# A change to a kernel

A Trainium2 kernel in raw Bass. Each change is traced through the code before it is run; then its result is given, and at the end why.

## The inputs

From the reference program:

~~~python
kernel_name = 'mk_recurrent_d1_jaxref_r4_34a3f0'
~~~

The reference program's inputs, by name, type and shape:

~~~text
L0_attn_x: float32 [4, 2048, 256]
L0_attn_Wq: float32 [256, 256]
L0_attn_bq: float32 [256]
L0_attn_Wk: float32 [256, 256]
L0_attn_bk: float32 [256]
L0_attn_Wv: float32 [256, 256]
L0_attn_bv: float32 [256]
L0_attn_gamma: float32 [1]
L0_ffn_w_gate: float32 [704, 256]
L0_ffn_w_up: float32 [704, 256]
L0_ffn_w_down: float32 [256, 704]
~~~

## The kernel

This version passes the check below. Parts that the changes do not touch are left out, as marked.

~~~python
from contextlib import ExitStack
import concourse.bass as bass
from concourse import mybir
from concourse.alu_op_type import AluOpType as ALU
ACT = mybir.ActivationFunctionType
AX = mybir.AxisListType
F32 = mybir.dt.float32
F16 = mybir.dt.float16
BF16 = mybir.dt.bfloat16
P = 128
D = 256
I = 704
BATCHES = 4
TOKENS = 2048
ROWS = BATCHES * TOKENS
PAIRS = ROWS // (2 * P)
PB = TOKENS // (2 * P)
# ... lines 18 to 22 left out
KD = D // P
NCH = 2 * I // P
LOCH = NCH // 2
# ... lines 26 to 34 stand in the diff
BIG = 2.0 ** 22
CUT = 1.5 * BIG
XSCALE = 256.0
# ... lines 38 to 40 left out
def build(nc, x, Wq, bq, Wk, bk, Wv, bv, gamma, w_gate, w_up, w_down, out):
    xf = x.rearrange("b c d -> (b c) d").rearrange("(u p j) d -> u p (j d)", p=P, j=2)
    of = out.rearrange("b c d -> (b c) d").rearrange("(u p j) d -> u p (j d)", p=P, j=2)
    with ExitStack() as ctx:
        def sb(name, shape, dt=F32):
            return ctx.enter_context(nc.sbuf_tensor(name, shape, dt))
# ... lines 47 to 50 left out
        GU = ps("GU", [P, 2, 2, 512])
        TR = ps("TR", [P, 2, 1024], F16)
        DS = ps("DS", [P, 512])
        G = ps("G", [P, 512])
        id16 = sb("id16", [P, P], F16)
# ... lines 56 to 62 stand in the diff
        wdT = sb("wdT", [P, NCH + LOCH + 1, D], F16)
        wqkv = sb("wqkv", [P, 2, KD, D])
        wqT = sb("wqT", [P, KD, D])
        wkT = sb("wkT", [P, KD, D])
# ... lines 67 to 81 left out
        xnT = sb("xnT", [P, RING, 2, 4, P], F16)
# ... lines 83 to 111 left out
        hs2 = sb("hs2", [P, 2, 2 * HB], F16)
        ht = sb("ht", [P, 6 * D])
        hT = sb("hT", [P, 6 * D])
        hg = sb("hg", [P, 6 * D], F16)
        hq = sb("hq", [P, 2, 2, 2 * I], F16)
        hqT = sb("hqT", [P, 2, NCH, P], F16)
# ... lines 118 to 123 stand in the diff
        nrm = sb("nrm", [P, 4])
        inv = sb("inv", [P, 4])
        tqrow = sb("tqrow", [1, D])
        wvk = sb("wvk", [P, KD, D + 2])
        raw = sb("raw", [P, KD, D])
# ... lines 129 to 150 left out
        spare = gring[:, :, :, :].rearrange("p a b c -> p (a b c)")[:, GUR * D:2 * GRING * D]
        w_t, w_T, w_g = ((a, b_, a) for a, b_ in ((ht, h[:, 1, :]), (hT, spare),
                                                  (hg, hqT[:, :, :, :].rearrange("p a b c -> p (a b c)"))))
        wn = xnat[:, RING - 9:RING, :, :].rearrange("p a b c -> p (a b c)")
# ... lines 155 to 158 left out
        names = """consts ones table w_in0 w_in1 w_in2 small_w x_in0 x_in1 stats aggr var_m var_e rstd nb_d xs_done xhi
            xlo xamax xss_d xrr_d xs1_d xs2_d xt_d xT_d xw_d xg_d xhiq xloq x_tr x_ev gu_d sil_d h_d ham_d
# ... lines 161 to 167 stand in the diff
        def wait(eng, name, value):
            if not (isinstance(value, int) and value <= 0):
                eng.wait_ge(S[name], value)
# ... lines 171 to 173 left out
        def ring(t, u, n):
            if isinstance(u, int):
                return t[:, u % n]
            k = t[:, bass.ds(u % n, 1)]
            dims = "b c" if len(t.shape) == 4 else "b c d"
            return k.rearrange(f"p a {dims} -> p (a b) {dims[2:]}")
        def rows(t, u):
            if isinstance(u, int):
                return t[u]
            return t[bass.ds(u.with_bounds(min_val=0, max_val=PAIRS - 1), 1)].rearrange("o p n -> p (o n)")
# ... lines 184 to 190 left out
            return ap.rearrange("p (n e) -> p n e", e=2)
        def spread(ap, blks):
# ... lines 193 to 202 stand in the diff
            return eng.snap(r, min_val=low, max_val=high)
        def drive(eng, iteration):
            for p in range(-LEADT, PB + 4):
                iteration(p, p % 2, 0, p - PB + 3)
            with eng.Fori(1, BATCHES - 1) as b:
                for i in range(4, PB + 4):
# ... lines 209 to 216 stand in the diff
                return on | dict(h=h_at is not None, e=p - LAGE < PAIRS, o=True)
            if isinstance(p, int):
                has = lambda u: 0 <= u < PAIRS
                return dict(xf=has(p + LEADA + 1), xa=has(p + LEADA), xb=has(p + LEADB), xt=has(p + LEADT), m=has(p), mb=has(p - 1),
                            h=has(p - LAGH), e=has(p - LAGE), o=has(p - LAGE - 1))
            return dict.fromkeys(("xf", "xa", "xb", "xt", "m", "mb", "h", "e", "o"), True)
        def at_end(p):
            return isinstance(p, int) and p - LAGE - 1 >= PAIRS - ENDS
# ... lines 225 to 231 stand in the diff
                out_.append((wraw[:, r0 * D:r1 * D], [paired(gun[q][:, r0 * D:r1 * D]) for q in range(2)], (r1 - r0) * XB))
            off = [0, 64]
# ... lines 234 to 237 left out
        def gate_up_copies(r):
            wview = wgu[:, :, :, :, :].rearrange("p q k m n -> p (q k) m n")
            tv = GU[:, r % 2, 0, :].rearrange("p (c n) -> p c n", c=4)
# ... lines 241 to 260 left out
        def _(sp):
# ... lines 262 to 286 left out
            def iteration(p, k, b=0, i=-1, tail=False, h_at=None):
                on = active(p, tail, h_at)
                if on["xf"]:
                    load_x(p + LEADA + 1, (k + LEADA + 1) % 2)
                if isinstance(p, int) and p == PAIRS - 1:
                    for name, value in (("xs_done", PAIRS), ("xlo", PAIRS), ("xt_d", PAIRS), ("xg_d", PAIRS)):
# ... lines 293 to 299 stand in the diff
                    wait(sp, "o_d", e + 1)
                    sp.dma_start(rows(of, e), end_row(p) if at_end(p) else o[:, 1 - k]).then_inc(S[f"out_d{1 - k}"], 16)
            drive(sp, iteration)
            sp.wait_ge(S["out_d0"], 8 * PAIRS)
            sp.wait_ge(S["out_d1"], 8 * PAIRS)
        @block.gpsimd
        def _(pool):
# ... lines 307 to 315 left out
            pool.wait_ge(S["ones"], 1)
# ... lines 317 to 331 left out
            def x_low(p, k):
                u, q = p + LEADA, (k + LEADA) % 2
                wait(pool, "xhi", u + 1)
                slot = ring(xnat, u, RING)
                g.tensor_tensor(slot[:, :, D:2 * D], xs[:, q], slot[:, :, 0:D], ALU.subtract).then_inc(S["xlo"], 1)
# ... lines 337 to 349 left out
            x_rstd(-2)
            w_divide(2)
# ... lines 352 to 357 stand in the diff
                    wait(pool, "gram_d", 2 * b + 2)
                if on["mb"]:
                    u, q = p - 1, (k + 1) % 2
                    wait(pool, "hrr_d", u + 1)
# ... lines 362 to 368 stand in the diff
                    x_low(p, k)
                    x_divide(p, k)
                if on["o"]:
                    e = p - LAGE - 1
                    wait(pool, "y_d", 2 * e + 2)
                    if at_end(p):
                        pool.wait_ge(S["xend_in"], 16 * ENDS)
                        g.tensor_tensor(end_row(p), y[:, 1 - k], end_row(p), ALU.add).then_inc(S["o_d"], 1)
                    else:
# ... lines 378 to 392 stand in the diff
        @block.scalar
        def _(act):
# ... lines 395 to 406 left out
            def attention_weights_out():
                for i, dst in enumerate((wqT, wkT)):
                    act.wait_ge(S["a_tr"], i + 1)
                    a.copy(dst[:, :, :], G[:, :].rearrange("p (k n) -> p k n", k=KD)).then_inc(S["a_ev"], 1)
                act.wait_ge(S["wvs_mm"], 1)
                a.copy(wvs[:, :], G[:, 0:D + 2]).then_inc(S["wvs_ev"], 1)
            def silu(p, j, c):
                n = 4 * p + 2 * j + c
                wait(act, "gu_d", n + 1)
                wait(act, "h_d", n - 1)
                if isinstance(n, int) and n == 0:
                    act.wait_ge(S["wkapd"], 1)
                a.activation(sil[:, c], GU[:, c, 0, 0:CH], ACT.Silu, scale=wkap[:, 0:1]).then_inc(S["sil_d"], 1)
            def hidden_out(p, j):
                n = 2 * (p - LAGH) + j
                wait(act, "down_d", n - 1)
                wait(act, "hA_tr", n + 1)
# ... lines 424 to 437 stand in the diff
                if e_on:
                    wait(act, "y_d", 2 * (p - LAGE))
                a.activation(ring(gring, u, GRING)[:, j], DS[:, 0:D], ACT.Silu,
                             scale=hun[:, (k - LAGH) % 2, j:j + 1]).then_inc(S["g_d"], 1)
            def x_abs(p, k):
                u = p + LEADB
                wait(act, "xt_d", u + 1)
# ... lines 445 to 450 left out
            def x_norm(p, k):
                u, q = p + LEADA, (k + LEADA) % 2
                wait(act, "nb_d", u + 1)
                wait(act, "xlo", u - 1)
# ... lines 455 to 463 left out
                a.copy(ring(xnat, u, RING)[:, :, 0:D], xs[:, q]).then_inc(S["xhi"], 1)
            act.wait_ge(S["consts"], 3)
            a.activation(sil[:, 0, 0:4], half[:, :], ACT.Silu).then_inc(S["table"], 1)
# ... lines 467 to 475 left out
            def down_out(p, j):
                for i, (n, c0, nc_) in down_slots(p, j):
                    act.wait_ge(S["w_tr"], GUR + i + 1)
                    a.copy(wdT[:, c0:c0 + nc_, n * P:(n + 1) * P],
                           TR[:, (i + j) % 2, 0:nc_ * P].rearrange("p (c m) -> p c m", m=P)).then_inc(S["w_ev"], 1)
            def iteration(p, k, b=0, i=-1, tail=False, h_at=None):
                on = active(p, tail, h_at)
                h_p = p if h_at is None else h_at
                if i == 3:
                    wait(act, "gram_d", 2 * b + 2)
                if on["xa"]:
                    x_norm(p, k)
                if on["m"]:
                    silu(p, 0, 0)
                down_out(p, 0)
                if on["h"]:
                    hidden_out(h_p, 0)
                if on["xb"]:
                    x_abs(p, k)
                if on["m"]:
                    silu(p, 0, 1)
# ... lines 497 to 503 stand in the diff
                    silu(p, 1, 0)
                down_out(p, 1)
                if on["h"]:
                    hidden_out(h_p, 1)
# ... lines 508 to 514 stand in the diff
        @block.vector
        def _(dve):
            v = nc.vector
            v.memset(ones32[:, :], 1.0).then_inc(S["ones"], 1)
            v.memset(lift[:, :], 0.0).then_inc(S["bpre"], 1)
            v.memset(Rx[:, :], 0.0).then_inc(S["bpre"], 1)
# ... lines 521 to 527 stand in the diff
            v.memset(lift[0:1, :], XSCALE).then_inc(S["bpre"], 1)
            v.memset(lift[32:33, :], XSCALE).then_inc(S["bpre"], 1)
            def x_front(p, k):
                u, q = p + LEADA, (k + LEADA) % 2
# ... lines 532 to 534 left out
            def x_var(p, part):
                u = p + LEADA
# ... lines 537 to 539 left out
                if part == 1:
# ... lines 541 to 543 left out
                    v.tensor_scalar(ve[:, :], mv[:, :, 1], EPS_LN, 1.0 / XSCALE ** 2, ALU.add, ALU.mult).then_inc(S["var_e"], 1)
            def x_scales(p, k, part):
                u, q = p + LEADA, (k + LEADA) % 2
                if part == 0:
                    wait(dve, "xs_done", u + 1)
                    v.tensor_reduce(xam[:, :], xs[:, q].rearrange("p j (b k) -> p (j b) k", b=XB), AX.X, ALU.max, apply_absolute_value=True).then_inc(S["xamax"], 1)
                if part == 1:
                    wait(dve, "xamax", u + 1)
                    v.tensor_scalar(xss[:, q], xam[:, :], TIE / 6.0, 1e-12 * XSCALE, ALU.mult, ALU.max).then_inc(S["xss_d"], 1)
# ... lines 553 to 560 left out
            def x_round(p, k, part):
                u, q = p + LEADB, (k + LEADB) % 2
                if part == 0:
                    wait(dve, "xT_d", u + 1)
                    v.scalar_tensor_tensor(xt[:, :], xT[:, :], CUT, xt[:, :], ALU.max, ALU.add).then_inc(S["xw_d"], 1)
# ... lines 566 to 575 left out
            def h_mul(p, k, j, c):
# ... lines 577 to 580 left out
                v.scalar_tensor_tensor(h[:, k, (2 * j + c) * CH:(2 * j + c + 1) * CH], GU[:, c, 1, 0:CH], wkap[:, 0:1],
                                       sil[:, c], ALU.mult, ALU.mult).then_inc(S["h_d"], 1)
            def h_scales(p, k, part):
                u, q = p, k
                if part == 0:
                    wait(dve, "h_d", 4 * u + 4)
# ... lines 587 to 594 left out
            def h_parts(p, k, part):
                u, q = p - 1, (k + 1) % 2
                if part == 0:
                    v.tensor_reduce(hmx[:, :], hss[:, :].rearrange("p (j b) -> p j b", j=2), AX.X, ALU.max).then_inc(S["hmx_d"], 1)
                if part == 1:
                    wait(dve, "hmx_d", u + 1)
                    v.reciprocal(hbe[:, :], hmx[:, :]).then_inc(S["hbe_d"], 1)
                    wait(dve, "g_d", 2 * (u - 1))
# ... lines 603 to 613 left out
            def h_round(p, k, part):
                u, q = p - 1, (k + 1) % 2
                if part == 0:
                    wait(dve, "hT_d", u + 1)
                    v.scalar_tensor_tensor(ht[:, 0:2 * I], hT[:, 0:2 * I], CUT, ht[:, 0:2 * I], ALU.max, ALU.add).then_inc(S["hw_d"], 1)
# ... lines 619 to 629 left out
            def e_mul(p, k, j, m_on):
                e = p - LAGE
                n = 2 * e + j
                wait(dve, "s_d", n + 1)
                wait(dve, "g_d", n + 1)
                if j == 0:
                    wait(dve, "o_d", e - 1)
                v.scalar_tensor_tensor(y[:, k, j * D:(j + 1) * D], s_bank(k, j, m_on), unm[:, 0:1],
                                       ring(gring, e, GRING)[:, j], ALU.mult, ALU.mult).then_inc(S["y_d"], 1)
            def answer(b, step):
                down = 1.0 / XSCALE ** 2
                if step in ("gram0", "gram1"):
                    m = int(step == "gram1")
                    wait(dve, "gram_d", 2 * b + m + 1)
                    v.tensor_scalar(HLs[:, m], G[:, D:2 * D], down, None, ALU.mult).then_inc(S["gram_e1"], 1)
                    wait(dve, "gram_e1", 2 * b + m + 1)
                    if m:
                        v.tensor_copy(As[:, 1, 0:P], HLs[:, 1, 0:P])
# ... lines 648 to 655 stand in the diff
                if step in ("t1q", "t1k"):
                    i, t1 = (0, t1q) if step == "t1q" else (1, t1k)
                    wait(dve, "t1_mm", 2 * b + i + 1)
                    for m in range(KD):
                        last = v.scalar_tensor_tensor(t1[:, m], bbc[:, i], scol[:, m:m + 1], G[:, m * D:(m + 1) * D],
                                                      ALU.mult, ALU.add)
                    last.then_inc(S["t1_ev"], 1)
                if step == "cols":
                    wait(dve, "col_mm", b + 1)
                    v.tensor_tensor(tcol[:, :], G[:, 0:4], bcolc[:, :], ALU.add).then_inc(S["tcol_d"], 1)
                    v.tensor_tensor(tqrow[:, :], G[0:1, D:2 * D], cbq[:, :], ALU.add).then_inc(S["row_ev"], 1)
                    wait(dve, "tcol_d", b + 1)
                    v.tensor_tensor(nrm[:, :], tcol[:, :], bcol[:, :], ALU.mult).then_inc(S["nrm1"], 1)
                if step == "norms":
                    wait(dve, "norm_mm", b + 1)
                    wait(dve, "nrm1", b + 1)
                    v.tensor_tensor(nrm[:, :], G[:, 0:4], nrm[:, :], ALU.add).then_inc(S["nrm2"], 1)
# ... lines 673 to 677 left out
                if step == "raw":
                    wait(dve, "raw_mm", b + 1)
                    v.tensor_copy(raw[:, :, :], G[:, :].rearrange("p (k n) -> p k n", k=KD)).then_inc(S["raw_ev"], 1)
                cs = css[:, :].rearrange("p (n c) -> p n c", c=2)
                if step == "tailor":
# ... lines 683 to 685 left out
                    v.tensor_copy(css[:, :], G[:, 0:4]).then_inc(S["cs_ev"], 1)
                    wait(dve, "cs_ev", b + 1)
                    v.scalar_tensor_tensor(den[:, :], tcol[:, 0:2], EPS_SUM, cs[:, :, 1], ALU.mult, ALU.add).then_inc(S["den1"], 1)
# ... lines 689 to 691 left out
                    v.tensor_scalar(den[:, :], den[:, :], float(D), None, ALU.add).then_inc(S["den3"], 1)
# ... lines 693 to 699 left out
                    for i in range(2):
                        v.scalar_tensor_tensor(mt[:, i, i * P:(i + 1) * P], wvs[:, i * P:(i + 1) * P], gt[:, i:i + 1], id32[:, :],
                                               ALU.mult, ALU.add).then_inc(S["tmp_d"], 1)
# ... lines 703 to 705 left out
                if step == "product":
# ... lines 707 to 710 left out
                    for i in range(2):
                        v.scalar_tensor_tensor(mt[:, i, 0:D], G[:, i * D:(i + 1) * D], gi[:, i:i + 1], mt[:, i, 0:D],
                                               ALU.mult, ALU.add).then_inc(S["mt_d"], 1)
                        v.scalar_tensor_tensor(mt[:, i, D:D + 1], cs[:, i, 0:1], gi[:, i:i + 1], rt[:, i:i + 1],
# ... lines 715 to 721 stand in the diff
                    wait(dve, "kap1", 2 * b + 2)
# ... lines 723 to 725 left out
                    gm = G[:, :].rearrange("p (k n) -> p k n", k=KD)
# ... lines 727 to 733 stand in the diff
                    v.scalar_tensor_tensor(Rx[32:33, :], G[0:1, 0:D], kap[0:1, 0:1], Rx[0:1, :], ALU.mult,
                                           ALU.subtract).then_inc(S["mats"], 1)
            def w_scales(z):
# ... lines 737 to 739 left out
                v.tensor_reduce(wam[:, own], src.rearrange("p (b k) -> p b k", k=BLK),
                                AX.X, ALU.max, apply_absolute_value=True).then_inc(S["wamax"], 1)
# ... lines 742 to 745 left out
            def w_largest():
                for m, own in enumerate((slice(0, GUR * XB), slice(192, 192 + 4 * CB))):
                    v.tensor_reduce(wmax[:, m:m + 1], wam[:, own], AX.X, ALU.max).then_inc(S["wmaxd"], 1)
            def w_parts():
# ... lines 750 to 752 left out
                v.tensor_scalar(wkap[:, 0:1], wbeta[:, 0:1], 1.0 / (XSCALE * TIE * TIE), None, ALU.mult).then_inc(S["wkapd"], 1)
# ... lines 754 to 764 left out
            def w_round(z):
# ... lines 766 to 768 left out
                v.scalar_tensor_tensor(w_t[z][:, 0:n], w_T[z][:, 0:n], CUT, w_t[z][:, 0:n], ALU.max, ALU.add).then_inc(S["wwd"], 1)
# ... lines 770 to 825 left out
            dve.wait_ge(S["bpre"], 8)
# ... lines 827 to 836 stand in the diff
                if on["xf"]:
                    x_front(p + 1, 1 - k)
                if on["xa"]:
                    x_scales(p, k, 0)
                if on["xf"]:
                    wait(dve, "stats", 2 * (p + LEADA + 1) + 2)
# ... lines 843 to 850 left out
                attention(0, 1)
# ... lines 852 to 857 left out
                if on["mb"]:
                    h_parts(p, k, 3)
                if on["xf"]:
# ... lines 861 to 866 stand in the diff
                    h_parts(p, k, 4)
# ... lines 868 to 871 left out
                if on["mb"]:
                    h_round(p, k, 0)
                if on["m"]:
                    h_mul(p, k, 1, 0)
                if on["xb"]:
                    x_round(p, k, 2)
                if on["mb"]:
                    h_round(p, k, 1)
                attention(1, 0)
# ... lines 881 to 884 left out
                attention(1, 1)
                if on["mb"]:
                    h_round(p, k, 3)
                if on["m"]:
                    h_scales(p, k, 0)
                if on["e"]:
                    e_mul(p, k, 1, on["m"])
                attention(1, 2)
                if on["m"]:
                    h_scales(p, k, 1)
                    h_scales(p, k, 2)
            drive(dve, iteration)
        @block.tensor
# ... lines 898 to 904 stand in the diff
                if i:
                    pe.wait_ge(S["a_ev"], i)
                for k in range(KD):
                    for n in range(KD):
                        last = t.transpose(G[:, k * D + n * P:k * D + (n + 1) * P], wqkv[:, i, n, k * P:(k + 1) * P], id32[:, :])
                last.then_inc(S["a_tr"], 1)
            pe.wait_ge(S["a_ev"], 2)
            for m in range(KD):
                last = t.matmul(G[:, 0:D + 2], ones32[:, :], wvx[:, m], start=(m == 0), stop=(m == KD - 1))
# ... lines 914 to 929 left out
            def down_transposes(p, j):
                for i, (n, c0, nc_) in down_slots(p, j):
# ... lines 932 to 934 left out
                    pe.wait_ge(S["x_ev"], 2 * (p + LEADT) + j)
# ... lines 936 to 939 left out
            def hidden_transposes(p, k, j, c, x_on):
# ... lines 941 to 946 left out
                if (j, c) == (0, 0):
                    if isinstance(u, int) and u == 0:
                        pe.wait_ge(S["x_ev"], 2 * (LAGH + LEADT) - 1)
                    else:
                        wait(pe, "hB_ev", 2 * u)
                if (j, c) == (0, 1):
                    if isinstance(u, int) and u + LAGH + LEADT > PAIRS:
                        wait(pe, "hA_ev", 2 * u)
                    else:
                        wait(pe, "x_ev", 2 * (u + LAGH + LEADT))
                if (j, c) == (1, 0):
                    wait(pe, "hB_ev", 2 * u + 1)
                if (j, c) == (1, 1):
                    if x_on:
                        wait(pe, "x_ev", 2 * (u + LAGH + LEADT) + 1)
# ... lines 962 to 967 left out
            def row_transposes(p, k, j, h_on):
                u, q = p + LEADT, (k + LEADT) % 2
                if j == 0:
                    wait(pe, "xhiq", u + 1)
                    wait(pe, "xloq", u + 1)
                    wait(pe, "xlo", u + 1)
                wait(pe, "x_ev", 2 * u - 1 + j)
                if h_on:
                    wait(pe, "hA_ev", 2 * (p - LAGH) + 1 + j)
# ... lines 977 to 986 left out
            def gate_up(p, k, j, c):
                n = 4 * p + 2 * j + c
                if c == 0:
                    wait(pe, "x_ev", 2 * p + 1 + j)
                wait(pe, "h_d", n - 1)
                terms = [(0, 0), (1, 0), (1, 1)]
                for i, (a_, b_) in enumerate(terms):
                    for kc in range(KD):
                        for m in range(2):
                            last = t.matmul(GU[:, c, m, 0:CH], xqT[:, k, j, 2 * a_ + kc], wgu[:, b_, kc, 2 * m + c],
                                            start=(i == 0 and kc == 0), stop=(i == 2 and kc == KD - 1))
                last.then_inc(S["gu_d"], 1)
            def down_product(p, k, j):
                n = 2 * (p - LAGH) + j
                wait(pe, "hA_ev", n + 1)
                wait(pe, "hB_ev", n + 1)
                wait(pe, "g_d", n)
                for z in range(NCH):
                    t.matmul(DS[:, 0:D], hqT[:, j, z], wdT[:, z], start=(z == 0), stop=False)
# ... lines 1006 to 1012 stand in the diff
                if m_on or (isinstance(p, int) and p == PAIRS):
                    wait(pe, "y_d", n)
                else:
# ... lines 1016 to 1060 stand in the diff
                    for k in range(KD):
                        for c in range(KD):
                            from_ = As if (k, c) == (1, 0) else HLs
                            last = t.transpose(G[:, k * D + c * P:k * D + (c + 1) * P], from_[:, c, k * P:(k + 1) * P], id32[:, :])
                    last.then_inc(S["lh_tr"], 1)
                if step in ("t1q", "t1k"):
                    wT = wqT if step == "t1q" else wkT
                    wait(pe, "G_ev", b + 1)
                    if step == "t1k":
                        wait(pe, "t1_ev", 2 * b + 1)
                    for m in range(KD):
                        for k in range(KD):
                            last = t.matmul(G[:, m * D:(m + 1) * D], Gs[:, k, m * P:(m + 1) * P], wT[:, k],
                                            start=(k == 0), stop=(k == KD - 1))
# ... lines 1075 to 1080 stand in the diff
                                t.matmul(G[:, 2 * i + n:2 * i + n + 1], wT[:, k, n * P:(n + 1) * P], scol[:, k:k + 1],
                                         start=(k == 0), stop=(k == KD - 1))
                    for k in range(KD):
                        last = t.matmul(G[0:1, D:2 * D], scol[:, k:k + 1], wqT[:, k], start=(k == 0), stop=(k == KD - 1))
                    last.then_inc(S["col_mm"], 1)
                if step == "norms":
                    wait(pe, "raw_ev", b + 1)
                    wait(pe, "prod_d", 2 * b + 2)
# ... lines 1089 to 1092 left out
                    last.then_inc(S["norm_mm"], 1)
                if step == "raw":
                    wait(pe, "t1_ev", 2 * b + 2)
# ... lines 1096 to 1100 left out
                if step == "tailor":
                    wait(pe, "nrm2", b + 1)
                    wait(pe, "wvk_d", b + 1)
                    for i in range(KD):
                        for m in range(KD):
                            last = t.matmul(G[:, 2 * i:2 * i + 2], raw[:, m, i * P:(i + 1) * P], wvk[:, m, D:D + 2],
                                            start=(m == 0), stop=(m == KD - 1))
                    last.then_inc(S["cs_mm"], 1)
                if step == "product":
                    wait(pe, "cs_ev", b + 1)
                    for i in range(KD):
                        for m in range(KD):
# ... lines 1113 to 1125 stand in the diff
                    last.then_inc(S["r_tr"], 1)
            def iteration(p, k, b=0, i=-1, tail=False, h_at=None):
# ... lines 1128 to 1136 stand in the diff
                    down_transposes(p, j)
                    if on["h"]:
                        hidden_transposes(h_p, k, j, 0, on["xt"])
                        hidden_transposes(h_p, k, j, 1, on["xt"])
                    attention(j, 0)
                    if on["m"]:
                        gate_up(p, k, j, 1)
                    if on["xt"]:
                        row_transposes(p, k, j, on["h"])
                    attention(j, 1)
# ... lines 1147 to 1153 stand in the diff
        "L0_attn_gamma", "L0_ffn_w_gate", "L0_ffn_w_up", "L0_ffn_w_down"]
_OUT = (4, 2048, 256)
# ... lines 1156 to 1169 left out
~~~

## The check

Each version is built for the chip and then run in the instruction-level simulator with its race detector on. The run must end, and the outputs must be finite and agree with the reference within bounds. A version can fail by a data race, a semaphore race, a deadlock, NaN or inf, wrong values, a read of memory that it has not written, or a refusal by the build. The simulator fills memory that was never written with NaN and refuses most reads of bytes that still belong to an earlier tile.

## Change 1, to the kernel above

~~~diff
--- before.py
+++ after.py
@@ -26,9 +26,9 @@
 GUR = 2 * I // P
 R0 = (GUR + 1) // 2
 RING = 12
-GRING = 8
+GRING = 10
 ENDS = PB - 1
-LEADA, LEADB, LEADT, LAGH, LAGE = 3, 2, 1, 2, PB
+LEADA, LEADB, LEADT, LAGH, LAGE = 3, 2, 1, 2, PB + 2
 EPS_LN = 1e-5
 EPS_SUM = 1e-6
 TIE = 1.0 + 2.0 ** -22
@@ -56,7 +56,6 @@
         id32 = sb("id32", [P, P])
         ones32 = sb("ones32", [P, P])
         perm16 = sb("perm16", [P, P], F16)
-        one16 = sb("one16", [P, 2], F16)
         lift = sb("lift", [P, P], F16)
         half = sb("half", [P, 4])
         wgu = sb("wgu", [P, 2, KD, 4, CH], F16)
@@ -118,6 +117,8 @@
         HLs = sb("HLs", [P, KD, D])
         As = sb("As", [P, KD, D])
         Gs = sb("Gs", [P, KD, D])
+        xsum = sb("xsum", [P, 2, 2 * PB])
+        ssum = sb("ssum", [P, 2])
         scol = sb("scol", [P, 2])
         t1q, t1k, prod = HLs, As, wqkv
         tcol = sb("tcol", [P, 4])
@@ -161,7 +162,7 @@
             hss_d hrr_d hmx_d hbe_d hsp_d hs1_d hs2_d hun_d ht_d hT_d hw_d hg_d hhiq hloq hA_tr hB_tr hA_ev
             hB_ev down_d g_d s_d y_d o_d xe_in0 xe_in1 xend_in out_d0 out_d1 wamax wmaxd walld wbet wkapd wssd wrrd
             ws1d ws2d wtd wTd wwd wgd whid wlod dupd w_tr w_ev wd_ev a_tr a_ev wvs_mm wvs_ev bpre gram_d
-            gram_e1 gram_e2 sum_mm sum_ev lh_tr G_ev t1_mm t1_ev prod1 prod_d col_mm norm_mm tcol_d
+            gram_e1 gram_e2 sum_rd sum_ev lh_tr G_ev t1_mm t1_ev prod1 prod_d col_mm norm_mm tcol_d
             nrm1 nrm2 row_ev inv_d wvk_d raw_mm raw_ev cs_mm cs_ev pm_mm den1 den2 den3 den4 gt_d gi_d rt_d
             tmp_d mt_d mtop_d mall_d kap1 kap_d m_tr r_tr mhi_d rhi_d mats""".split()
         S = {n: sem(n) for n in names}
@@ -193,10 +194,20 @@
             return ap.rearrange("p (n o e) -> p n o e", o=1, e=2).broadcast_to([P, blks // 2, BLK, 2])
         def spread_in_order(ap, blks):
             return ap.rearrange("p (n e o) -> p n e o", o=1, e=2).broadcast_to([P, blks // 2, 2, BLK])
-        STEPS = {(0, 0, 0): "sums", (0, 0, 1): "gram0", (0, 1, 0): "gram1", (0, 1, 1): "cols",
-                 (1, 0, 0): "turn", (1, 0, 1): "t1q", (1, 1, 0): "t1k", (1, 1, 1): "raw",
-                 (2, 0, 0): "norms", (2, 0, 1): "weigh", (2, 1, 0): "tailor", (2, 1, 1): "product",
-                 (3, 0, 0): "high_low", (3, 0, 1): "row"}
+        ASKS = {(-1, 1, 2): "gram0_first", (0, 0, 1): "gram0_last", (1, 0, 1): "gram1", (2, 0, 1): "cols",
+                (2, 1, 0): "turn", (2, 1, 2): "t1q", (3, 0, 1): "t1k", (3, 1, 1): "raw", (4, 0, 0): "norms",
+                (4, 0, 2): "tailor", (4, 1, 0): "product", (5, 0, 0): "high_low", (5, 0, 1): "row"}
+        ANSWERS = {(0, 1, 0): "gram0", (1, 1, 0): "gram1", (2, 0, 0): "sums", (2, 1, 0): "cols", (2, 1, 1): "turn",
+                   (3, 0, 0): "t1q", (3, 1, 0): "t1k", (4, 0, 0): "raw", (4, 0, 1): "norms", (4, 0, 2): "weigh",
+                   (4, 1, 0): "tailor", (4, 1, 1): "product", (5, 0, 0): "high_low", (5, 0, 1): "row"}
+        ASKS_END = {(-1, 1, 2): "gram0_first", (0, 0, 1): "gram0_last", (1, 0, 1): "gram1", (2, 0, 1): "cols",
+                    (2, 1, 0): "turn", (2, 1, 1): "t1q", (2, 1, 2): "t1k", (3, 0, 0): "raw", (3, 0, 1): "norms",
+                    (3, 0, 2): "tailor", (3, 1, 1): "product", (4, 1, 2): "high_low_row"}
+        ANSWERS_END = {(0, 1, 0): "gram0", (1, 1, 0): "gram1", (2, 0, 0): "sums", (2, 1, 0): "cols", (2, 1, 1): "turn",
+                       (2, 1, 2): "t1q", (3, 0, 0): "t1k", (3, 0, 1): "raw", (3, 0, 2): "norms", (3, 1, 0): "weigh",
+                       (3, 1, 1): "tailor", (3, 1, 2): "product", (4, 1, 2): "high_low_row"}
+        def at_step(table, table_end, b, at):
+            return (table_end if isinstance(b, int) and b == BATCHES - 1 else table).get(at)
         def own_value(eng, value, low, high):
             r = eng.alloc_register()
             eng.reg_add(r, value, 0)
@@ -209,8 +220,8 @@
                     iteration(b * PB + i, i % 2, b, i - PB + 3)
             for p in range(3 * PB + 4, PAIRS + 1):
                 iteration(p, p % 2, BATCHES - 1, p - 4 * PB + 3)
-            for p in range(PAIRS + 1, PAIRS + PB + 1):
-                iteration(p, p % 2, tail=True, h_at=PAIRS + 1 if p == PAIRS + 3 else None)
+            for p in range(PAIRS + 1, PAIRS + LAGE + 1):
+                iteration(p, p % 2, BATCHES - 1, p - 4 * PB + 3, tail=True, h_at=p if p == PAIRS + 1 else None)
         def active(p, tail, h_at):
             if tail:
                 on = dict.fromkeys(("xf", "xa", "xb", "xt", "m", "mb"), False)
@@ -225,7 +236,7 @@
         def end_row(p):
             return xend[p - (LAGE + 1) - (PAIRS - ENDS)]
         def s_bank(k, j, m_on):
-            return G[:, 0:D] if m_on else GU[:, j, k, 0:D]
+            return DS[:, D:2 * D] if m_on else GU[:, j, k, 0:D]
         def w_units():
             out_ = []
             for r0, r1 in ((0, R0), (R0, GUR)):
@@ -293,7 +304,7 @@
                         sp.wait_ge(S[name], value)
                     for z in range(ENDS):
                         sp.dma_start(xend[z], rows(xf, PAIRS - ENDS + z)).then_inc(S["xend_in"], 16)
-                if on["e"] and not tail and not (isinstance(p, int) and p - LAGE >= PAIRS - ENDS):
+                if on["e"] and not (isinstance(p, int) and p - LAGE >= PAIRS - ENDS):
                     sp.dma_start(xe[:, k], rows(xf, p - LAGE)).then_inc(S[f"xe_in{k}"], 16)
                 if on["o"]:
                     e = p - LAGE - 1
@@ -352,6 +363,12 @@
             x_low(-2, 0)
             x_divide(-2, 0)
             x_rstd(-1)
+            def norm_products(b):
+                for z, (t1, wT) in enumerate(((t1q, wqT), (t1k, wkT))):
+                    wait(pool, "t1_ev", 2 * b + z + 1)
+                    g.tensor_tensor(prod[:, z], t1[:, :, :], wT[:, :, :], ALU.mult).then_inc(S["prod1"], 1)
+                    wait(pool, "prod1", 2 * b + z + 1)
+                    g.tensor_tensor(prod[:, z, 0], prod[:, z, 0], prod[:, z, 1], ALU.add).then_inc(S["prod_d"], 1)
             def iteration(p, k, b=0, i=-1, tail=False, h_at=None):
                 on = active(p, tail, h_at)
                 if i == 3:
@@ -362,7 +379,10 @@
                     wait(pool, "hg_d", u)
                     g.tensor_tensor(paired(ht[:, 0:2 * I]), paired(h[:, q]), spread(hrr[:, q], 4 * CB),
                                     ALU.mult).then_inc(S["ht_d"], 1)
-                if i == 2:
+                last_batch = isinstance(b, int) and b == BATCHES - 1
+                if last_batch and i == 3:
+                    norm_products(b)
+                if i == (3 if last_batch else 4):
                     wait(pool, "nrm2", b + 1)
                     g.tensor_tensor(inv[:, :], nrm[:, :], half[:, :], ALU.pow).then_inc(S["inv_d"], 1)
                 if on["xa"]:
@@ -378,15 +398,11 @@
                         wait(pool, f"xe_in{1 - k}", 8 * (e - (1 - k)) + 16)
                         wait(pool, f"out_d{1 - k}", 8 * (e - (1 - k)))
                         g.tensor_tensor(o[:, 1 - k], y[:, 1 - k], xe[:, 1 - k], ALU.add).then_inc(S["o_d"], 1)
-                if i == 1:
-                    for z, (t1, wT) in enumerate(((t1q, wqT), (t1k, wkT))):
-                        wait(pool, "t1_ev", 2 * b + z + 1)
-                        g.tensor_tensor(prod[:, z], t1[:, :, :], wT[:, :, :], ALU.mult).then_inc(S["prod1"], 1)
-                        wait(pool, "prod1", 2 * b + z + 1)
-                        g.tensor_tensor(prod[:, z, 0], prod[:, z, 0], prod[:, z, 1], ALU.add).then_inc(S["prod_d"], 1)
+                if i == 3 and not last_batch:
+                    norm_products(b)
                 if on["xf"]:
                     x_rstd(p + 1)
-                if i == 2:
+                if i == (3 if last_batch else 4):
                     wait_apart(pool, "mtop_d", b + 1)
                     g.partition_all_reduce(mall[:, :], mtop[:, :], P, bass.bass_isa.ReduceOp.max).then_inc(S["mall_d"], 1)
             drive(pool, iteration)
@@ -424,14 +440,21 @@
                 a.copy(hqT[:, j, 0:6], TR[:, j, 0:6 * P].rearrange("p (c m) -> p c m", m=P)).then_inc(S["hA_ev"], 1)
                 wait(act, "hB_tr", n + 1)
                 a.copy(hqT[:, j, 6:NCH], TR[:, 1 - j, 0:5 * P].rearrange("p (c m) -> p c m", m=P)).then_inc(S["hB_ev"], 1)
-            def rows_out(p, k, j, e_on):
+            def rows_out(p, k, j, e_on, b, i):
                 u, q = p + LEADT, (k + LEADT) % 2
+                at = (i + PB - 2) % PB * 2
+                if i == 2 and j == 0:
+                    wait(act, "sum_ev", b + 1)
                 wait(act, "x_tr", 2 * u + j + 1)
                 wait(act, "gu_d", 4 * (u - 1))
                 if e_on:
                     wait(act, "s_d", 2 * (p - LAGE))
                 a.copy(xqT[:, q, j], TR[:, j, 0:512].rearrange("p (c m) -> p c m", m=P))
-                a.copy(ring(xnT, u, RING)[:, j], TR[:, j, 512:1024].rearrange("p (c m) -> p c m", m=P)).then_inc(S["x_ev"], 1)
+                rows_ = ring(xnT, u, RING)[:, j].rearrange("p (z m) t -> p z m t", m=KD)
+                from_ = TR[:, j, 512:1024].rearrange("p (z m t) -> p z m t", z=2, m=KD)
+                for m in range(KD):
+                    last = a.activation(rows_[:, :, m], from_[:, :, m], ACT.Copy, accum_out=xsum[:, m, at + j:at + j + 1])
+                last.then_inc(S["x_ev"], 1)
             def g_out(p, k, j, e_on):
                 u = p - LAGH
                 wait(act, "down_d", 2 * u + j + 1)
@@ -497,7 +520,7 @@
                 if on["mb"]:
                     h_abs(p)
                 if on["xt"]:
-                    rows_out(p, k, 0, on["e"])
+                    rows_out(p, k, 0, on["e"], b, i)
                 if on["h"]:
                     g_out(h_p, k, 0, on["e"])
                 if on["m"]:
@@ -508,7 +531,7 @@
                 if on["m"]:
                     silu(p, 1, 1)
                 if on["xt"]:
-                    rows_out(p, k, 1, on["e"])
+                    rows_out(p, k, 1, on["e"], b, i)
                 if on["h"]:
                     g_out(h_p, k, 1, on["e"])
             drive(act, iteration)
@@ -521,7 +544,6 @@
             v.memset(wvx[:, :, D + 1:D + 2], 1.0).then_inc(S["bpre"], 1)
             for n in range(2):
                 v.memset(dn[1][n][:, 0:64], 0.0).then_inc(S["dupd"], 1)
-            v.memset(one16[:, :], 1.0).then_inc(S["ones"], 1)
             dve.wait_ge(S["consts"], 4)
             v.tensor_copy(paired_in_order(perm16[:, :]), in_order(id16[:, :])).then_inc(S["ones"], 1)
             dve.wait_ge(S["bpre"], 3)
@@ -648,8 +670,10 @@
                     v.scalar_tensor_tensor(As[:, m, m * P:D], G[:, m * P:D], down, HLs[:, m, m * P:D],
                                            ALU.mult, ALU.add).then_inc(S["gram_e2"], 1)
                 if step == "sums":
-                    wait(dve, "sum_mm", b + 1)
-                    v.tensor_scalar(scol[:, :], G[:, 0:2], 1.0 / XSCALE, None, ALU.mult).then_inc(S["sum_ev"], 1)
+                    wait(dve, "x_ev", 2 * (b + 1) * PB)
+                    v.tensor_reduce(ssum[:, :], xsum[:, :, :], AX.X, ALU.add).then_inc(S["sum_rd"], 1)
+                    wait(dve, "sum_rd", b + 1)
+                    v.tensor_scalar(scol[:, :], ssum[:, :], 1.0 / XSCALE, None, ALU.mult).then_inc(S["sum_ev"], 1)
                 if step == "turn":
                     wait(dve, "lh_tr", b + 1)
                     v.tensor_tensor(Gs[:, :, :], G[:, :].rearrange("p (k n) -> p k n", k=KD), As[:, :, :], ALU.add).then_inc(S["G_ev"], 1)
@@ -715,7 +739,7 @@
                                                ALU.mult, ALU.add).then_inc(S["mt_d"], 1)
                     wait(dve, "mt_d", 4 * b + 4)
                     v.tensor_reduce(mtop[:, :], mt[:, :, :], AX.XY, ALU.max, apply_absolute_value=True).then_inc(S["mtop_d"], 1)
-                if step == "high_low":
+                if step in ("high_low", "high_low_row"):
                     wait(dve, "mall_d", b + 1)
                     v.tensor_scalar(unm[:, :], mall[:, :], 1.0 / (MTOP * XSCALE), None, ALU.mult).then_inc(S["kap1"], 1)
                     v.reciprocal(kap[:, :], mall[:, :]).then_inc(S["kap1"], 1)
@@ -727,7 +751,7 @@
                     v.tensor_scalar(Mx[:, 0], gm, kap[:, 0:1], None, ALU.mult).then_inc(S["mhi_d"], 1)
                     wait(dve, "mhi_d", b + 1)
                     v.scalar_tensor_tensor(Mx[:, 1], gm, kap[:, 0:1], Mx[:, 0], ALU.mult, ALU.subtract).then_inc(S["mats"], 1)
-                if step == "row":
+                if step in ("row", "high_low_row"):
                     wait(dve, "r_tr", b + 1)
                     v.tensor_scalar(Rx[0:1, :], G[0:1, 0:D], kap[0:1, 0:1], None, ALU.mult).then_inc(S["rhi_d"], 1)
                     wait(dve, "rhi_d", b + 1)
@@ -827,10 +851,11 @@
             def iteration(p, k, b=0, i=-1, tail=False, h_at=None):
                 on = active(p, tail, h_at)
                 def attention(j, c):
-                    if (i, j, c) in STEPS:
-                        if STEPS[(i, j, c)] == "high_low":
-                            wait(dve, "y_d", 2 * (p - LAGE))
-                        answer(b, STEPS[(i, j, c)])
+                    step = at_step(ANSWERS, ANSWERS_END, b, (i, j, c))
+                    if step == "high_low":
+                        wait(dve, "y_d", 2 * (p - LAGE))
+                    if step:
+                        answer(b, step)
                 if on["m"]:
                     h_mul(p, k, 0, 0)
                 attention(0, 0)
@@ -861,6 +886,7 @@
                     x_var(p + 1, 1)
                 if on["e"]:
                     e_mul(p, k, 0, on["m"])
+                attention(0, 2)
                 if on["xb"]:
                     x_round(p, k, 0)
                 if on["mb"]:
@@ -898,7 +924,7 @@
         def _(pe):
             t = nc.tensor
             pe.wait_ge(S["consts"], 5)
-            pe.wait_ge(S["ones"], 3)
+            pe.wait_ge(S["ones"], 2)
             pe.wait_ge(S["small_w"], 16 * (8 + 3 * KD))
             pe.wait_ge(S["bpre"], 3)
             for i in range(2):
@@ -1006,7 +1032,7 @@
                 for z in range(LOCH + 1):
                     last = t.matmul(DS[:, 0:D], hqT[:, j, LOCH + z], wdT[:, NCH + z], start=False, stop=(z == LOCH))
                 last.then_inc(S["down_d"], 1)
-            def s_product(p, k, j, b, last_step, m_on):
+            def s_product(p, k, j, b, first, m_on):
                 e = p - LAGE
                 n = 2 * e + j
                 bank = s_bank(k, j, m_on)
@@ -1016,45 +1042,30 @@
                     wait(pe, "y_d", n - 3)
                 if isinstance(p, int) and p == PAIRS and j == 0:
                     pe.wait_ge(S["h_d"], 4 * PAIRS)
-                if last_step:
-                    wait(pe, *answered(b, last_step))
+                if first:
+                    wait(pe, "mats", 2 * b + 2)
                 slot = ring(xnT, e, RING)
                 for i, (a_, b_) in enumerate(((1, 0), (0, 0), (0, 1))):
                     for kc in range(KD):
                         t.matmul(bank, slot[:, j, 2 * a_ + kc], Mx[:, b_, kc], start=(i == 0 and kc == 0), stop=False)
                 t.matmul(bank, lift[:, :], Rx[:, :], start=False, stop=True).then_inc(S["s_d"], 1)
-            def answered(b, step):
-                return {"gram0": ("gram_e2", 2 * b + 1), "gram1": ("gram_e2", 2 * b + 2), "sums": ("sum_ev", b + 1),
-                        "turn": ("G_ev", b + 1), "t1q": ("t1_ev", 2 * b + 1), "t1k": ("t1_ev", 2 * b + 2),
-                        "cols": ("nrm1", b + 1), "norms": ("nrm2", b + 1), "weigh": ("nrm2", b + 1),
-                        "raw": ("raw_ev", b + 1), "tailor": ("cs_ev", b + 1),
-                        "product": ("mt_d", 4 * b + 4), "high_low": ("mats", 2 * b + 1), "row": ("mats", 2 * b + 2)}[step]
             def tile(first, n):
                 return ring(xnat, first + n // 2, RING)[:, n % 2]
             def ask(b, step):
                 tiles = TOKENS // P
-                if step in ("sums", "gram0", "gram1"):
+                if step in ("gram0_first", "gram0_last", "gram1"):
                     first = b * PB if isinstance(b, int) else own_value(pe, b * PB, PB, (BATCHES - 2) * PB)
-                if step in ("gram0", "gram1"):
                     m = int(step == "gram1")
-                    wait(pe, "xlo", (b + 1) * PB)
-                    wait(pe, "xhi", (b + 1) * PB)
-                    wait(pe, *(("gram_e2", 2 * b + 1) if m else ("sum_ev", b + 1)))
-                    for n in range(tiles):
+                    n0, n1 = {"gram0_first": (0, PB), "gram0_last": (PB, tiles), "gram1": (0, tiles)}[step]
+                    wait(pe, "xlo", b * PB + n1 // 2)
+                    wait(pe, "xhi", b * PB + n1 // 2)
+                    wait(pe, *(("gram_e2", 2 * b + 1) if m else ("mats", 2 * b)))
+                    for n in range(n0, n1):
                         x_ = tile(first, n)
                         last = t.matmul(G[:, m * P:2 * D], x_[:, m * P:(m + 1) * P], x_[:, m * P:2 * D],
                                         start=(n == 0), stop=(n == tiles - 1))
-                    last.then_inc(S["gram_d"], 1)
-                if step == "sums":
-                    wait(pe, "xlo", (b + 1) * PB)
-                    wait(pe, "xhi", (b + 1) * PB)
-                    for m in range(KD):
-                        for n in range(tiles):
-                            x_ = tile(first, n)
-                            for z in range(2):
-                                last = t.matmul(G[:, m:m + 1], x_[:, z * D + m * P:z * D + (m + 1) * P], one16[:, 0:1],
-                                                start=(n == 0 and z == 0), stop=(n == tiles - 1 and z == 1))
-                    last.then_inc(S["sum_mm"], 1)
+                    if n1 == tiles:
+                        last.then_inc(S["gram_d"], 1)
                 if step == "turn":
                     wait(pe, "nrm1", b + 1)
                     wait(pe, "row_ev", b + 1)
@@ -1075,6 +1086,7 @@
                     last.then_inc(S["t1_mm"], 1)
                 if step == "cols":
                     wait(pe, "gram_e2", 2 * b + 2)
+                    wait(pe, "sum_ev", b + 1)
                     for i, wT in enumerate((wqT, wkT)):
                         for n in range(KD):
                             for k in range(KD):
@@ -1113,13 +1125,13 @@
                             last = t.matmul(G[:, i * D:(i + 1) * D], raw[:, m, i * P:(i + 1) * P], wvk[:, m, 0:D],
                                             start=(m == 0), stop=(m == KD - 1))
                     last.then_inc(S["pm_mm"], 1)
-                if step == "high_low":
+                if step in ("high_low", "high_low_row"):
                     wait(pe, "mt_d", 4 * b + 4)
                     for k in range(KD):
                         for i in range(KD):
                             last = t.transpose(G[:, k * D + i * P:k * D + (i + 1) * P], mt[:, i, k * P:(k + 1) * P], id32[:, :])
                     last.then_inc(S["m_tr"], 1)
-                if step == "row":
+                if step in ("row", "high_low_row"):
                     wait(pe, "mats", 2 * b + 1)
                     for i in range(KD):
                         last = t.transpose(G[0:1, i * P:(i + 1) * P], mt[:, i, D:D + 1], id32[:, :])
@@ -1128,9 +1140,9 @@
                 on = active(p, tail, h_at)
                 h_p = p if h_at is None else h_at
                 def attention(j, c):
-                    if (i, j, c) in STEPS:
-                        wait(pe, "y_d", 2 * (p - LAGE) + j + c // 2)
-                        ask(b, STEPS[(i, j, c)])
+                    step = at_step(ASKS, ASKS_END, b, (i, j, c))
+                    if step:
+                        ask(b, step)
                 for j in range(2):
                     if on["m"]:
                         gate_up(p, k, j, 0)
@@ -1147,7 +1159,7 @@
                     if on["h"]:
                         down_product(h_p, k, j)
                     if on["e"]:
-                        s_product(p, k, j, b, STEPS.get((i, j, 1)) or STEPS.get((i, j, 0)), on["m"])
+                        s_product(p, k, j, b, i == 5 and j == 0, on["m"])
                     attention(j, 2)
             drive(pe, iteration)
 _INS = ["L0_attn_x", "L0_attn_Wq", "L0_attn_bq", "L0_attn_Wk", "L0_attn_bk", "L0_attn_Wv", "L0_attn_bv",
~~~

### Trace

1. The diff, in order.
 - Constants: `GRING` 8→10, `LAGE` 8→10 (`PB`=8, `PAIRS`=32, `KD`=2).
 - `one16` goes; `xsum` [P,2,16] and `ssum` [P,2] come.
 - Semaphore `sum_mm` becomes `sum_rd`.
 - `STEPS` splits into `ASKS`/`ANSWERS` and `_END` forms for batch 3.
 - `drive`: the tail runs p=33..42 with b=3, i=4..13, and the last hidden work moves to p=33.
 - `s_bank`: `G[:, 0:D]` becomes `DS[:, D:2*D]` while `m_on`.
 - SP: `xe` loads also in the tail.
 - Pool: `norm_products`, `inv` and `mall` move to other i.
 - ACT: `rows_out` copies with `accum_out` into `xsum`.
 - DVE: `sums` reduces `xsum`; `high_low_row` and slot (0,2) are added.
 - PE: sums matmuls go, gram0 is split, `s_product` waits on `mats`, and `attention` loses its `y_d` wait.

2. Iteration numbers. Batch 0 has i=p-5. The `Fori` gives b=1,2, with p=12 → i=-1 and p=19 → i=6. The last part gives p=28 → -1 and p=32 → 3, and the tail p=33 → 4. Every batch meets i=-1..5 exactly once. `first` at i=5 is p=8b+10, so e=p-10=8b, the first pair of the batch; for b=3, p=34 and e=24. It agrees.

3. Rings. `xnT`: u=p+1 overwrites pair p-11. `wait(act, "s_d", 2 * (p - LAGE))` covers e through p-11. `gring`: u=p-2 overwrites p-12, covered by `y_d` at 2(p-10). `xnat`: gram1 of batch 0 reads pairs 0..7 at p=6; pair 12 overwrites slot 0 at p=9, after ACT's wait on `gram_d` at i=3 (p=8). `spare` grows from 1280 to 2304 elements. These close.

4. `xsum`: is each column written before it is read? At p=-1, i=-6, so `at`=0; u=7 at i=1 gives 14; u=8 at i=2 gives 0 again. The reader waits `wait(dve, "x_ev", 2 * (b + 1) * PB)`, i.e. 16 for batch 0, when u=7, j=1 is done. The overwrite at i=2 waits for `sum_ev`, raised after `sum_rd`. DVE reaches `sums` at (2,0,0) behind only `h_mul(p,0,0)`, whose `silu` stands before `rows_out` on ACT, so there is no cycle. At p=31 `xt` is off, and `x_ev` already reaches 64.

5. Are the values the same? `p (z m) t` puts the high part in blocks 0,1 and the low in 2,3, which is how `slot[:, j, 2 * a_ + kc]` reads them. Summing z and t for one m is the old sum over high and low for one feature block. The scalar-table page says the accumulator output adds fp32 results along the free dim. The form of `row_transposes` is left out; `s_product`, which contracts xnT with Mx, needs the same row order.

6. Attention chain, middle batch. gram0_first (i=-1) waits `xlo`, `xhi` ≥ 8b+4 and `mats` ≥ 2b; gram0_last waits 8b+8. The group stays open in G, and nothing else writes G between. turn ask (2,1,0) follows `nrm1` and is answered at (2,1,1); t1q (2,1,2) answered (3,0,0); t1k (3,0,1) answered (3,1,0); raw (3,1,1) answered (4,0,0); norms ask (4,0,0) needs `raw_ev` from DVE (4,0,0) and `prod_d` from Pool at i=3. Pool at i=4 needs `nrm2` from (4,0,1). weigh at (4,0,2) feeds the tailor ask. product answered (4,1,1) gives `mtop_d` for Pool's reduction, and `mall_d` serves (5,0,0). No cycle shows in the printed lines.

7. Last batch. At p=32 PE's tailor ask (3,0,2) stops until weigh at DVE (3,1,0). Between, DVE has `h_parts` and `h_round`, with `m`, `xb` and `xf` off; Pool made `ht_d` before its `norm_products`. product is answered at (3,1,2), Pool reduces at i=3, and high_low_row runs at (4,1,2) after `e_mul(p,1)` of e=23. `mats` reaches 8 before `s_product` at p=34. It closes.

8. Residual input. Tail loads happen for p=33,34 (e=23,24); `at_end` begins at e=25. Slot parity holds because `LAGE` is even, and SP's earlier `o_d` wait covers e-2. It closes.

9. DS now holds two products in one bank: 512 fp32 is exactly 2 KiB. `down_product` fills `DS[:, 0:D]` and raises `down_d`; PE's next work is `s_product`, whose first matmul writes `DS[:, D:2*D]` with `start`. First question: does that start spoil the down sum? That group has already ended with `stop`, and the PSUM page says only bits are cleared, not data. The sums survive.

10. Second question: does anything hold `s_product` until ACT has read DS? `g_out` waits `down_d` at 2u+j+1 and reads `DS[:, 0:D]`, raising `g_d`. With `m_on`, `s_product` waits only `wait(pe, "y_d", n)`, n=2(p-10)+j, plus `mats` once. Take p=12, j=0: n=4, so `y_d` covers e=0,1, whose `e_mul` needed `g_d` ≥ 4. The current `g_out` is u=10, `g_d` number 21. Nothing reaches it. ACT may read one half while PE writes the other. The function's lines are all printed, through the first diff hunk, the body and the next hunk, so no hidden wait stands here.

11. The opposite side: `e_mul(p,k,0)` reads `DS[:, D:2*D]` after `s_d`; PE goes on to `down_product(p,k,1)`, which waits `hA_ev`, `hB_ev` and `g_d` ≥ n, not `y_d`. `g_out(p,k,0)` waited only for `y_d` ≥ 2(p-10), not for this `e_mul`. So VectorE may read while TensorE writes the same bank.

12. The columns are disjoint, so does it matter? The Trainium skill's PSUM page says a TensorE write with a ScalarE or VectorE read in one bank × quadrant collides even at disjoint columns, and asks for semaphores by bank. All four quadrants are used here. Before the change s lay in G and DS had only the down product, with `g_d` ordering reader and writer.

13. Weighing. Chain, rings and sums close as far as the printed lines go. The unordered pair is the `s_product` write against the `g_out` read, first met at p=10, the first iteration with `e` on, and again in each later iteration with `m` on; step 11's pair comes next. Both are bank conflicts, not byte overlaps; a detector that compares bytes alone would let them through and the values would stand. The forecast is a data race by PSUM bank, with that reservation.

Verdict before the run: it fails with a data race (chance of passing: 42 in 100).

### Result

The version failed with a data race.

~~~text
PsumBankConflict: PSUM bank conflict (core 0): Activation READ(DS) and the earlier PE WRITE(DS) both use PSUM bank 6, partitions 0-31, and nothing orders them: the earlier instruction is PE instruction #1337 and engine Activation is only synchronized with PE instructions through #1330.
Prior Instruction I-7081 :  PE Matmult out=[dt.float32@DS_set+256:[[512, 128], [1, 256]]] in=[dt.float16@Rx_set:[[256, 128], [1, 256]], dt.float16@lift_set:[[128, 128], [1, 128]]] start_tensor_calc=False stop_tensor_calc=True tile_size=(128, 128) tile_position=(0, 0)  update:S[s_d]++1
Current Instruction I-1576 : ACT Activation wait:S[down_d]>=17 out=[dt.float32@gring_set+4096:[[5120, 128], [1, 256]]] in=[dt.float32@DS_set:[[512, 128], [1, 256]], 0, dt.float32@hun_set:[[8, 128], [1, 1]], 0] func=ActivationFunctionType.Silu  update:S[g_d]++1
~~~

## Trying a fix

Step 10 found it. The reader is `g_out` at p=10, j=0: `down_d` >= 17 is 2*8+1. PE instruction #1337 is the closing `Rx` matmul of `s_product` into DS+256; ACT knows PE only through #1330. The patch also orders step 11's reverse pair.

~~~diff
--- before.py
+++ after.py
@@ -1028,4 +1028,5 @@
                 wait(pe, "hB_ev", n + 1)
                 wait(pe, "g_d", n)
+                wait(pe, "y_d", 2 * (p - LAGE) + j)
                 for z in range(NCH):
                     t.matmul(DS[:, 0:D], hqT[:, j, z], wdT[:, z], start=(z == 0), stop=False)
@@ -1037,4 +1038,6 @@
                 n = 2 * e + j
                 bank = s_bank(k, j, m_on)
+                if m_on:
+                    wait(pe, "g_d", 2 * (p - LAGH) + j + 1)
                 if m_on or (isinstance(p, int) and p == PAIRS):
                     wait(pe, "y_d", n)
~~~

Each use of DS now runs down product, `g_out`, `s_product`, `e_mul`, then the next down product, so TensorE, ScalarE and VectorE take turns on the bank. The new waits could close a cycle, but `g_out` and `e_mul` need only PE work issued earlier, as far as printed; `h_abs` likely does too. The remaining risk is a second fault in the re-timed attention chain or the tail, hidden so far by this early stop. Chance of passing: 77 in 100.

The patched version failed with a data race.

~~~text
RaceCondition: Single-core race (core 0)
WRITE(unm) without proper synchronization with prior op READ(unm) which is DVE instruction #1356, but this WRITE is only synchronized with DVE instructions through #1355.
Prior Instruction I-5321 : DVE TensorScalarPtr wait:S[g_d]>=48 out=[dt.float32@y_set+768:[[1024, 128], [1, 256]]] in=[dt.float32@GU_set+1536:[[2048, 128], [1, 256]], dt.float32@unm_set:[[1, 128], [1, 1]], dt.float32@gring_set+1792:[[5120, 128], [1, 256]]] op0=AluOpType.mult reverse0=False op1=AluOpType.mult reverse1=False apply_transpose=False is_tensor_scalar_addr=False is_scalar_tensor_tensor=True is_tensor_tensor_scan=False negate_second_output=False  update:S[y_d]++1
[cut]
~~~

### A second try, on top of the first

The DS conflict is gone and a fault it hid now shows. The prior instruction reads `unm` and waits `g_d` >= 48, so n=47, e=23, j=1, p=33: `e_mul(p, k, 1)` of batch 3 at i=4. The current instruction is cut, but its `unm` write fits the first `tensor_scalar` of `high_low_row`. `ANSWERS_END` puts that at (4,1,2), directly behind this `e_mul`. `attention` waits on `y_d` only where step equals `high_low`; the combined name added by the change skips that wait, so DVE instruction #1356 may still read `unm`. The repair must wait for `y_d` of this iteration's second half: 2*(33-10)+2 = 48. Copying the old value, 46, would miss it. `high_low` itself, at (5,0,0), needs only 2*(p-LAGE), which covers every earlier `e_mul`.

~~~diff
--- before.py
+++ after.py
@@ -855,4 +855,6 @@
                     if step == "high_low":
                         wait(dve, "y_d", 2 * (p - LAGE))
+                    if step == "high_low_row":
+                        wait(dve, "y_d", 2 * (p - LAGE) + 2)
                     if step:
                         answer(b, step)
~~~

The wait for 48 covers #1356 before `unm` is rewritten, and it can always be met, since both halves of e=23 are issued earlier on the same engine. `Mx` and `Rx` are safe too: each `e_mul` has waited for its `s_d`. The reordered END steps keep their own semaphore chains as far as printed. What remains is the tail after p=33, where a further hidden fault may wait. Chance of passing: 85 in 100.

The patched version passed the check.

The run confirms that both data races are gone; the patched version was not run on a chip. The patch cures both faults and keeps the change. It gives up the overlap of `s_product` with `g_out`, and that of `down_product` with `e_mul`. No run tested either hunk of the first try alone. The new `y_d` wait in `down_product` orders more than DS needs at p=32, j=1 and at p=33, where s lies in `GU`. The first forecast's word on `h_abs` guessed at left-out lines.

## Why change 1 failed

The Trainium skill's PSUM page decides the first fault: order goes by bank and quadrant, so a TensorE write overlapping a ScalarE read collides even at disjoint columns. On a chip the outputs could be wrong. Before the change s lay in G while `m` was on, and `g_d` ordered DS.

The second fault rests on the rule that VectorE's queue order does not show that an earlier read has completed. Overwriting an operand that an earlier VectorE instruction reads needs a wait that covers its reader, or an explicit drain. `high_low` at (3, 0, 0) had that wait, and its count was enough, because every `e_mul` issued before it stood in an earlier iteration.

The trace in hindsight. The forecast was right about the kind of failure, and step 10 decided it; its p=12 figures hold. The result settles step 13's reservation: for two engines in PSUM the detector judges by bank and quadrant, not by bytes alone. Step 7 placed `high_low_row` after `e_mul` of e=23 and said "It closes"; that was false, since it missed the rewrite of `unm`, which showed once the first race was gone. Step 13 repeats the error where it says that the chain closes. Step 11's second pair was not reported by any run. It is likely real, though some PE lines before it are left out, and the patched version orders it with the `y_d` wait in `down_product`. Steps 5 and 6 rest partly on left-out lines; the pass of the patched version agrees with them.

To carry over. When a change moves a matmul output into the free columns of a PSUM bank that another engine reads, check that a semaphore orders each such write after every pending read of that bank in the same quadrants, and the reverse, since disjoint columns do not separate them. When it moves or renames a step, check that the step's guard waits come along and that their counts cover the reads now just ahead of it.
